# Graph attention over sorted edges with residual addition and layer normalization

A Trainium2 kernel in Tile, and a series of changes to it. Each change is traced through the code, then its result is given.

The kernel first builds two node tables in DRAM: `hr`, split into three bf16 pieces, and `hlx`, which holds `hl` beside `x`. A pipelined loop then walks 131 groups of at most 768 destination-sorted edges. GpSimd gathers source rows, TensorE does one-hot matmuls for scores and segment sums in PSUM, ScalarE does the exponentials, the square roots, most copies and the final scaling, and VectorE does most of the remaining elementwise work. A running shift and a carried row link each group to the next, and finished batches are normalized and stored in windows of 112 rows. Semaphores follow from the recorded reads and writes of pool tiles whose tags share slots, and a flag computed at the end selects `general_path` when the window assumptions fail.

## The reference

~~~python
import numpy as np
import jax
import jax.numpy as jnp
def _softmax(x, axis=-1):
    return jax.nn.softmax(x, axis=axis)
def _gelu(x):
    return jax.nn.gelu(x, approximate=True)
def _silu(x):
    return jax.nn.silu(x)
def _sigmoid(x):
    return jax.nn.sigmoid(x)
def _layernorm(x, axis=-1, eps=1e-05):
    m = jnp.mean(x, axis=axis, keepdims=True)
    v = jnp.var(x, axis=axis, keepdims=True)
    return (x - m) / jnp.sqrt(v + eps)
def _scatter_add(tgt, idx, src, axis=0):
    return tgt.at[idx].add(src)
def _segment_sum(src, seg, n):
    return jax.ops.segment_sum(src, seg, n)
kernel_name = 'mk_gnn_resnorm_d1_gnn_r8_120e50'
def setup_inputs(seed: int=0):
    np.random.seed(seed)
    _w = jnp.asarray
    def _rec_inputs():
        import jax
        import jax.numpy as jnp
        _gk = jax.random.key(seed)
        x = -0.000202 + 1 * jax.random.normal(jax.random.fold_in(_gk, 1), (6250, 128), jnp.float32)
        src = jax.random.randint(jax.random.fold_in(_gk, 2), (100000,), 0, 6250, jnp.int32)
        dst = jnp.minimum((6250 * jax.random.uniform(jax.random.fold_in(_gk, 3), (100000,)) ** 2.0).astype(jnp.int32), 49999)
        _o = jnp.argsort(dst, stable=True)
        src = src[_o]
        dst = dst[_o]
        edge_attr_128 = -8.16379e-05 + 0.999858 * jax.random.normal(jax.random.fold_in(_gk, 12), (100000, 128), jnp.float32)
        return (x, src, dst, edge_attr_128)
    x, src, dst, edge_attr_128 = _rec_inputs()
    def _L0_gnn_setup():
        import jax, jax.numpy as jnp
        import numpy as np
        N, E, D = (6250, 100000, 128)
        SLOPE = 0.2
        key = jax.random.key(seed)
        ks = jax.random.split(key, 8)
        x = jax.random.normal(ks[0], (N, D), dtype=jnp.float32)
        alpha = jax.random.normal(ks[1], (E, D), dtype=jnp.float32)
        Wl = jax.random.normal(ks[2], (D, D), dtype=jnp.float32) / np.sqrt(D).astype(np.float32)
        bl = jax.random.normal(ks[3], (D,), dtype=jnp.float32) * 0.01
        Wr = jax.random.normal(ks[4], (D, D), dtype=jnp.float32) / np.sqrt(D).astype(np.float32)
        br = jax.random.normal(ks[5], (D,), dtype=jnp.float32) * 0.01
        src = jax.random.randint(ks[6], (E,), 0, N, dtype=jnp.int64)
        dst = jax.random.randint(ks[7], (E,), 0, N, dtype=jnp.int64)
        return {'x': x, 'alpha': alpha, 'Wl': Wl, 'bl': bl, 'Wr': Wr, 'br': br, 'src': src, 'dst': dst}
    _L0_gnn_all = _L0_gnn_setup()
    _L0_gnn_in = {k: v for k, v in _L0_gnn_all.items() if k in ('Wl', 'bl', 'Wr', 'br')}
    del _L0_gnn_all
    return {'x': x, 'src': src, 'dst': dst, 'edge_attr_128': edge_attr_128, 'L0_gnn_Wl': _L0_gnn_in['Wl'], 'L0_gnn_bl': _L0_gnn_in['bl'], 'L0_gnn_Wr': _L0_gnn_in['Wr'], 'L0_gnn_br': _L0_gnn_in['br']}
def reference(x, src, dst, edge_attr_128, L0_gnn_Wl, L0_gnn_bl, L0_gnn_Wr, L0_gnn_br):
    import jax
    import jax.numpy as jnp
    def _L0_gnn_ref(x, alpha, Wl, bl, Wr, br, src, dst):
        import jax, jax.numpy as jnp
        import numpy as np
        N, E, D = (6250, 100000, 128)
        SLOPE = 0.2
        n_nodes = x.shape[0]
        hl = x @ Wl.T + bl
        hr = x @ Wr.T + br
        s = (jnp.take(hl, src, axis=0) + jnp.take(hr, dst, axis=0)) * alpha
        s = jnp.where(s >= 0, s, SLOPE * s)
        smax = jax.ops.segment_max(s, dst, num_segments=n_nodes)
        e = jnp.exp(s - jnp.take(smax, dst, axis=0))
        denom = jax.ops.segment_sum(e, dst, num_segments=n_nodes)
        att = e / jnp.take(denom, dst, axis=0)
        msg = jnp.take(x, src, axis=0) * att
        return jax.ops.segment_sum(msg, dst, num_segments=n_nodes)
    x = _layernorm(x + _L0_gnn_ref(x, edge_attr_128, L0_gnn_Wl, L0_gnn_bl, L0_gnn_Wr, L0_gnn_br, src, dst), axis=-1)
    return x
_drawn_inputs = setup_inputs
def setup_inputs(seed=0):
    import zlib
    import numpy as np
    out = dict(_drawn_inputs(seed))
    spreads = {}
    factors = {'L0_gnn_bl': 8.0, 'L0_gnn_br': 8.0}
    for name, (base, spread) in spreads.items():
        noise = np.random.default_rng([zlib.crc32(name.encode()), seed]).standard_normal(out[name].shape)
        drawn = base * np.exp(spread * noise) if base else spread * noise
        out[name] = jnp.asarray(drawn.astype(out[name].dtype))
    for name, factor in factors.items():
        out[name] = (out[name] * factor).astype(out[name].dtype)
    return out
~~~

## The kernel

This version passes the check below.

~~~python
from contextlib import ExitStack
import numpy as np
import concourse.bacc as bacc
import concourse.bass as bass
import concourse.tile as tile
from concourse import mybir
from concourse.bass_utils import run_bass_kernel_spmd
F32 = mybir.dt.float32
BF16 = mybir.dt.bfloat16
I32 = mybir.dt.int32
AF = mybir.ActivationFunctionType
OP = mybir.AluOpType
AX = mybir.AxisListType
ET = mybir.EngineType
D = 128
GE = 768
JT = GE // 128
HJ = 3
WIN = 112
AHEAD = 10
LOADS = 3
BMAX = 8
GX = 9
DECAY = 40.0
SL = WIN + 1
SLOPE = 0.2
EPS = 1e-5
TINY = 1e-30
DMIN = 1e-20
def groups_of(E):
    out, e, t = [], 0, 0
    while True:
        n = min(GE, E - e)
        J = -(-n // 128)
        out.append((e, -(-n // J), J, t))
        t += J
        if e + n >= E:
            return out, t
        e += GE - 1
def divisor(n, cap=128):
    return max(d for d in range(1, cap + 1) if n % d == 0)
def batches_of(G):
    ends, left = [], G
    tail = [1, 1, 2, 4]
    while tail and sum(tail) > G // 2:
        tail.pop()
    body = G - sum(tail)
    sizes = [BMAX] * (body // BMAX)
    if body % BMAX:
        sizes.append(body % BMAX)
    return sizes + tail[::-1]
def gnn_kernel(tc, x, xT, srcT, drow, dA, dB, gmeta, gcol, alpha, WlrT, bl, br, ident, iota, dseq, sseq, out):
    nc = tc.nc
    NPAD, E = x.shape[0], dA.shape[0] * dA.shape[1]
    N = out.shape[0] - WIN
    GR, T = groups_of(E)
    G = len(GR)
    NB = NPAD // 128
    Pc, Cc = dA.shape
    with ExitStack() as top:
        const = top.enter_context(tc.tile_pool(name="const", bufs=1))
        dram = top.enter_context(tc.tile_pool(name="dram", bufs=1, space=bass.MemoryType.DRAM))
        hr = dram.tile([NPAD, 3 * D], BF16, name="hr")
        idt = const.tile([128, 128], F32, name="idt")
        hlx = dram.tile([NPAD, 2 * D], F32, name="hlx")
        rel = dram.tile([G, GE], BF16, name="rel")
        wlr = const.tile([128, 2 * D], F32, name="wlr")
        wl = wlr[:, :D]
        ones = const.tile([128, 1], F32, name="ones")
        flag = const.tile([1, 1], I32, name="flag")
        with ExitStack() as ctx:
            gx = ctx.enter_context(tc.tile_pool(name="gx", bufs=AHEAD + 2))
            ld = ctx.enter_context(tc.tile_pool(name="ld", bufs=LOADS + 1))
            wk = ctx.enter_context(tc.tile_pool(name="wk", bufs=2))
            ps = ctx.enter_context(tc.tile_pool(name="ps", bufs=1, space=bass.MemoryType.PSUM))
            ctx.enter_context(tc.manual_schedule())
            src_sb = const.tile([128, T], I32, name="src_sb")
            nc.sync.dma_start(src_sb, srcT)
            XG, AL, DR, HW, XW = {}, {}, {}, {}, {}
            OHT, OH, XT, S, R, SUM, DT, NT, CP, SC, HS, TM = ({} for _ in range(12))
            def gather(g):
                e0, npg, J, t0 = GR[g]
                XG[g] = gx.tile([128, JT, 2 * D], F32, name="xg")
                for j in range(J):
                    o, i = (XG[g][:npg, j, D:], x) if g < GX else (XG[g][:npg, j, :], hlx)
                    nc.gpsimd.indirect_dma_start(
                        out=o, out_offset=None, in_=i,
                        in_offset=bass.IndirectOffsetOnAxis(ap=src_sb[:npg, t0 + j:t0 + j + 1], axis=0))
            for g in range(min(AHEAD, GX, G)):
                gather(g)
            gc = const.tile([128, -(-G // 128)], F32, name="gc")
            gci = const.tile([128, -(-G // 128)], I32, name="gci")
            nc.scalar.dma_start(gci, gcol)
            nc.vector.tensor_copy(gc, gci)
            nc.vector.memset(gc[0:1, 0:1], 0.0)
            for i in range(0, G, 128):
                n = min(128, G - i)
                di = wk.tile([128, GE], I32, name="di", bufs=1)
                nc.scalar.dma_start(di[:n], drow[i:i + n, :])
                do = wk.tile([128, GE], BF16, name="do", bufs=1)
                nc.vector.tensor_scalar(do[:n], di[:n], gc[:n, i // 128:i // 128 + 1], None, op0=OP.subtract)
                nc.scalar.dma_start(rel[i:i + n, :], do[:n])
            met = const.tile([128, 2, G], I32, name="met")
            nc.scalar.dma_start(met, bass.AP(tensor=gmeta.tensor, offset=gmeta.offset,
                                             ap=[[0, 128], [G, 2], [1, G]]))
            iop = const.tile([128, 1], F32, name="iop")
            nc.scalar.dma_start(iop, iota)
            nc.sync.dma_start(wlr, WlrT)
            bb = const.tile([128, 2, D], F32, name="bb")
            for i, b in enumerate((bl, br)):
                nc.scalar.dma_start(bb[:, i, :], bass.AP(tensor=b.tensor, offset=b.offset, ap=[[0, 128], [1, D]]))
            nc.scalar.dma_start(idt, ident)
            first, last = met[:, 0, :], met[:, 1, :]
            wf = const.tile([128, G], F32, name="wf")
            nc.vector.tensor_copy(wf, first)
            nc.vector.memset(wf[:, 0:1], 0.0)
            wi = const.tile([1, G], I32, name="wi")
            nc.vector.tensor_copy(wi, wf[0:1, :])
            scal = const.tile([128, G], F32, name="scal")
            nc.vector.tensor_copy(scal, iop.to_broadcast([128, G]))
            nc.vector.tensor_tensor(scal[0:1, :], last[0:1, :], wf[0:1, :], op=OP.subtract)
            nc.vector.memset(ones, 1.0)
            tiny = const.tile([128, 1], F32, name="tiny")
            nc.vector.memset(tiny, TINY)
            epsc = const.tile([128, 1], F32, name="epsc")
            nc.vector.memset(epsc, EPS)
            low = const.tile([SL, G], F32, name="low")
            bsum = const.tile([128, D], F32, name="bsum")
            nc.vector.tensor_add(bsum, bb[:, 0, :], bb[:, 1, :])
            idb = const.tile([128, 128], BF16, name="idb")
            nc.vector.tensor_copy(idb, idt)
            HWB, XWB = [], []
            for i in range(LOADS + 1):
                HWB.append(const.tile([SL, 3, D], BF16, name=f"hw{i}"))
                nc.vector.memset(HWB[i][0:1], 0.0)
            for i in range(LOADS + 5):
                XWB.append(const.tile([SL, D], F32, name=f"xw{i}"))
                nc.vector.memset(XWB[i][0:1], 0.0)
            CB = 4
            chunks = [(b, min(CB, NB - b)) for b in range(0, NB, CB)]
            xts, hb, hl, hh = {}, {}, {}, {}
            def table_load(i):
                b, k = chunks[i]
                xts[i] = wk.tile([128, CB * 128], F32, name="xts", tag="r", bufs=3)
                nc.sync.dma_start(xts[i][:, :k * 128], xT[:, b * 128:(b + k) * 128])
            def rows(i):
                b, k = chunks[i]
                return slice(b * 128, (b + k) * 128)
            for i in range(min(2, len(chunks))):
                table_load(i)
            for i in range(len(chunks) + 4):
                if i + 2 < len(chunks):
                    table_load(i + 2)
                if i < len(chunks):
                    b, k = chunks[i]
                    p = ps.tile([128, CB, D], F32, name="hs", bufs=2)
                    q = ps.tile([128, CB, D], F32, name="xtp", bufs=2)
                    for j in range(k):
                        nc.tensor.matmul(p[:, j], xts[i][:, j * 128:(j + 1) * 128], wlr[:, D:], start=True, stop=True)
                    for j in range(k):
                        nc.tensor.matmul(q[:, j], xts[i][:, j * 128:(j + 1) * 128], wl, start=True, stop=True)
                    hb[i] = wk.tile([128, CB, D], F32, name="hb", bufs=6)
                    nc.vector.tensor_tensor(hb[i][:, :k], p[:, :k], bsum[:, None, :].to_broadcast([128, k, D]),
                                            op=OP.add)
                n = len(chunks)
                if 0 <= i - 2 < n:
                    j, k = i - 2, chunks[i - 2][1]
                    nc.vector.tensor_tensor(hb[j][:, :k], hb[j][:, :k], hh[j][:, :k, 0, :], op=OP.subtract)
                if 0 <= i - 4 < n:
                    j, k = i - 4, chunks[i - 4][1]
                    nc.vector.tensor_tensor(hh[j][:, :k, 2, :], hb[j][:, :k], hh[j][:, :k, 1, :], op=OP.subtract)
                    nc.scalar.dma_start(hr[rows(j), :].rearrange("(k p) d -> p k d", p=128),
                                        hh[j][:, :k].rearrange("p k t d -> p k (t d)"))
                if 0 <= i - 1 < n:
                    j, k = i - 1, chunks[i - 1][1]
                    hh[j] = wk.tile([128, CB, 3, D], BF16, name="hh", tag="oh", bufs=5)
                    nc.scalar.activation(hh[j][:, :k, 0, :], hb[j][:, :k], AF.Copy)
                if 0 <= i - 3 < n:
                    j, k = i - 3, chunks[i - 3][1]
                    nc.scalar.activation(hh[j][:, :k, 1, :], hb[j][:, :k], AF.Copy)
                if i < n:
                    k = chunks[i][1]
                    hl[i] = wk.tile([128, CB, D], F32, name="hl", bufs=3)
                    nc.scalar.activation(hl[i][:, :k], q[:, :k], AF.Copy)
                    nc.sync.dma_start(hlx[rows(i), :D].rearrange("(k p) d -> p k d", p=128), hl[i][:, :k])
                    nc.sync.dma_start(hlx[rows(i), D:], x[rows(i), :])
            for g in range(GX, min(AHEAD, G)):
                gather(g)
            def loads(g):
                e0, npg, J, t0 = GR[g]
                AL[g] = ld.tile([128, JT, D], F32, name="al")
                nc.sync.dma_start(AL[g][:npg, :J, :], bass.AP(
                    tensor=alpha.tensor, offset=alpha.offset + e0 * D, ap=[[J * D, npg], [D, J], [1, D]]))
                DR[g] = ld.tile([128, GE], BF16, name="dr")
                nc.sync.dma_start(DR[g], bass.AP(tensor=rel.tensor, offset=rel.offset + g * GE, ap=[[0, 128], [1, GE]]))
            def win(g):
                return nc.values_load(wi[0:1, g:g + 1], engines=[ET.SP], min_val=0, max_val=N - 1,
                                      skip_runtime_bounds_check_because="dst holds node numbers")
            def windows(g):
                w = win(g)
                HW[g] = HWB[g % len(HWB)]
                nc.sync.dma_start(HW[g][1:SL].rearrange("p k d -> p (k d)"), hr[bass.ds(w, WIN), :])
                XW[g] = XWB[g % len(XWB)]
                nc.sync.dma_start(XW[g][1:SL], x[bass.ds(w, WIN), :])
            def halves(g):
                e0, npg, J, t0 = GR[g]
                return [(h, j0, min(HJ, J - j0)) for h, j0 in enumerate(range(0, J, HJ))]
            def onehot_rows(g):
                e0, npg, J, t0 = GR[g]
                OHT[g] = wk.tile([SL, GE], BF16, name="oht", bufs=3)
                n = npg * J
                nc.vector.tensor_scalar(OHT[g][:, :n], DR[g][:SL, :n], scal[:SL, g:g + 1], None, op0=OP.is_equal)
            def transposes(g):
                e0, npg, J, t0 = GR[g]
                OH[g] = wk.tile([128, JT, SL], F32, name="oh", tag="oh", bufs=5)
                if g < GX:
                    XT[g] = wk.tile([128, JT, 128], F32, name="xt", tag="xt")
                    for h, j0, k in halves(g):
                        p = ps.tile([128, HJ, 128], F32, name="xtp", bufs=2)
                        for j in range(k):
                            nc.tensor.transpose(p[:, j, :npg], XG[g][:npg, j0 + j, D:], idt[:npg, :npg])
                        nc.scalar.activation(XT[g][:, j0:j0 + k, :npg], p[:, :k, :npg], AF.Copy)
                q = ps.tile([128, JT, SL + 1], BF16, name="ohp")
                for j in range(J):
                    nc.tensor.transpose(q[:npg, j, :SL], OHT[g][:, j * npg:(j + 1) * npg], idb[:SL, :SL])
                nc.scalar.activation(OH[g][:npg, :J], q[:npg, :J, :SL], AF.Copy)
            def scores(g):
                e0, npg, J, t0 = GR[g]
                S[g] = wk.tile([128, JT, D], F32, name="s")
                for h, j0, k in halves(g):
                    p = ps.tile([128, HJ, D], F32, name="hs", bufs=2)
                    HS[g, h] = p
                    if g >= GX:
                        nc.tensor.matmul(p[:npg, :k, :], idt[:npg, :npg], XG[g][:npg, j0:j0 + k, :D],
                                         start=True, stop=False)
                    for j in range(k):
                        o = (j0 + j) * npg
                        if g < GX:
                            nc.tensor.matmul(p[:npg, j, :], XT[g][:, j0 + j, :npg], wl, start=True, stop=False)
                        for i in range(3):
                            nc.tensor.matmul(p[:npg, j, :], OHT[g][:, o:o + npg], HW[g][:, i, :],
                                             start=False, stop=(i == 2 and (g < GX or j == k - 1)))
            def times_alpha(g, h):
                e0, npg, J, t0 = GR[g]
                if h >= len(halves(g)):
                    return
                _, j0, k = halves(g)[h]
                m = wk.tile([128, 1], F32, name="m", bufs=4)
                nc.vector.tensor_tensor_reduce(
                    S[g][:npg, j0:j0 + k].rearrange("p j d -> p (j d)"),
                    HS[g, h][:npg, :k].rearrange("p j d -> p (j d)"),
                    AL[g][:npg, j0:j0 + k].rearrange("p j d -> p (j d)"),
                    scale=1.0, scalar=0.0 if h == 0 else TM[g][:npg], op0=OP.mult, op1=OP.max, accum_out=m[:npg])
                TM[g] = m
            def lrelu(g):
                e0, npg, J, t0 = GR[g]
                s = S[g][:npg, :J].rearrange("p j d -> p (j d)")
                nc.vector.scalar_tensor_tensor(s, s, SLOPE, s, op0=OP.mult, op1=OP.max)
            def group_max(g):
                e0, npg, J, t0 = GR[g]
                m = TM[g]
                TM[g] = ps.tile([128, 128], F32, name="tm")
                nc.tensor.transpose(TM[g][:, :npg], m[:npg].to_broadcast([npg, 128]), idt[:npg, :npg])
            TL = {}
            def shift0(g):
                npg = GR[g][1]
                TL[g] = wk.tile([128, 1], F32, name="tl")
                nc.vector.tensor_reduce(TL[g], TM[g][:, :npg], axis=AX.X, op=OP.max)
            def shift1(g):
                NT[g] = wk.tile([128, 1], F32, name="nt", bufs=3)
                if g == 0:
                    nc.vector.tensor_scalar(NT[g], TL[g], -1.0, None, op0=OP.mult)
                else:
                    nc.vector.tensor_scalar(NT[g], TL[g], CP[g], -1.0, op0=OP.max, op1=OP.mult)
            def shift2(g):
                if g + 1 < G:
                    CP[g + 1] = wk.tile([128, 1], F32, name="cp", bufs=3)
                    nc.vector.tensor_scalar(CP[g + 1], NT[g], -1.0, -DECAY, op0=OP.mult, op1=OP.add)
            def exps(g):
                e0, npg, J, t0 = GR[g]
                R[g] = wk.tile([128, JT, 2 * D], F32, name="r", tag="r", bufs=3)
                nc.scalar.activation(R[g][:npg, :J, :D], S[g][:npg, :J], AF.Exp, bias=NT[g][:npg], scale=1.0)
                if g > 0:
                    SC[g] = wk.tile([1, 1], F32, name="sc")
                    nc.scalar.activation(SC[g], NT[g - 1][0:1], AF.Exp, bias=NT[g][0:1], scale=-1.0)
            def weighted(g):
                e0, npg, J, t0 = GR[g]
                nc.vector.tensor_mul(R[g][:npg, :J, D:], R[g][:npg, :J, :D], XG[g][:npg, :J, D:])
            def sums(g, part):
                e0, npg, J, t0 = GR[g]
                js = list(range(J - 1, -1, -1))
                if part == 0:
                    SUM[g] = ps.tile([SL, 2 * D], F32, name="sum", bufs=2)
                for j in js[:J // 2] if part == 0 else js[J // 2:]:
                    nc.tensor.matmul(SUM[g], OH[g][:npg, j, :], R[g][:npg, j, :], start=(j == J - 1), stop=(j == 0))
            def carry(g):
                if g + 1 < G:
                    nc.scalar.activation(R[g + 1][0:1, 0, :], SUM[g][0:1, :], AF.Copy, scale=SC[g + 1])
                DT[g] = wk.tile([SL, D], F32, name="dt")
                nc.scalar.activation(DT[g], SUM[g][:, :D], AF.Identity, bias=tiny[:SL], scale=1.0)
                z = wk.tile([SL, D], F32, name="z", bufs=1)
                nc.scalar.activation(z, SUM[g][:, :D], AF.Exp, scale=-1.0 / DMIN, accum_out=low[:, g:g + 1])
            BT = {}
            bsz = batches_of(G)
            g0 = 0
            for bi, k in enumerate(bsz):
                for i in range(k):
                    BT[g0 + i] = (bi, i, k)
                g0 += k
            YB, MV, VV, RS, RD, ST = ({} for _ in range(6))
            def combine0(g):
                RD[g] = wk.tile([SL, D], F32, name="rd")
                nc.vector.reciprocal(RD[g], DT[g])
            def combine1(g):
                nc.vector.tensor_mul(RD[g], SUM[g][:, D:], RD[g])
            def combine2(g):
                bi, i, k = BT[g]
                if i == 0:
                    YB[bi] = wk.tile([SL, BMAX, D], F32, name="yb", bufs=4)
                    MV[bi] = wk.tile([SL, BMAX, 2], F32, name="mv", bufs=4)
                nc.vector.tensor_add(YB[bi][:, i, :], RD[g], XW[g])
            def combine3(g):
                bi, i, k = BT[g]
                ST[g] = wk.tile([SL, 6], F32, name="st")
                nc.vector.bn_stats(ST[g], YB[bi][:, i, :])
            def combine4(g):
                bi, i, k = BT[g]
                nc.vector.bn_aggr(MV[bi][:, i, :], ST[g])
            def rstd0(bi):
                k = bsz[bi]
                VV[bi] = wk.tile([SL, BMAX], F32, name="vv")
                nc.scalar.activation(VV[bi][:, :k], MV[bi][:, :k, 1], AF.Sqrt, bias=epsc[:SL], scale=1.0)
            def rstd1(bi):
                k = bsz[bi]
                RS[bi] = wk.tile([SL, 2, BMAX], F32, name="rs", bufs=4)
                nc.vector.reciprocal(RS[bi][:, 0, :k], VV[bi][:, :k])
                nc.vector.scalar_tensor_tensor(RS[bi][:, 1, :k], MV[bi][:, :k, 0], -1.0, RS[bi][:, 0, :k],
                                               op0=OP.mult, op1=OP.mult)
            def finish(g):
                bi, i, k = BT[g]
                o = wk.tile([SL, D], F32, name="o", bufs=3)
                nc.scalar.activation(o, YB[bi][:, i, :], AF.Identity, bias=RS[bi][:, 1, i:i + 1],
                                     scale=RS[bi][:, 0, i:i + 1])
                w = win(g)
                nc.sync.dma_start(out[bass.ds(w, WIN), :], o[1:SL])
            pending, todo0, todo1 = [], [], []
            for g in range(min(LOADS, G)):
                loads(g)
                windows(g)
            onehot_rows(0)
            chk = const.tile([128, 8], F32, name="chk")
            def checks():
                nc.vector.memset(chk, 0.0)
                da = wk.tile([Pc, Cc], I32, name="da", tag="xt")
                db = wk.tile([Pc, Cc], I32, name="db", tag="xt")
                nc.sync.dma_start(da, dA)
                nc.sync.dma_start(db, dB)
                junk = wk.tile([128, max(Cc, G)], F32, name="junk", bufs=1)
                nc.vector.scalar_tensor_tensor(junk[:Pc, :Cc], da, 1.0, db, op0=OP.mult,
                                               op1=OP.not_equal, accum_out=chk[:Pc, 0:1])
                nc.vector.scalar_tensor_tensor(junk[:Pc, :Cc], da, 1.0, db, op0=OP.mult,
                                               op1=OP.is_gt, accum_out=chk[:Pc, 1:2])
                nc.vector.scalar_tensor_tensor(junk[:1, :G], last[:1], -float(WIN - 1), wf[:1], op0=OP.add,
                                               op1=OP.is_gt, accum_out=chk[:1, 2:3])
                nc.vector.tensor_scalar(chk[:1, 3:4], wf[:1, G - 1:G], float(N - WIN), None, op0=OP.is_lt)
            for t in range(G + 4):
                a, c, d, e = t - 1, t - 2, t - 3, t - 4
                A, C, DD, EE = 0 <= a < G, 0 <= c < G, 0 <= d < G, 0 <= e < G
                if EE:
                    carry(e)
                for _ in range(1 if t < G - 24 else 2):
                    if pending:
                        finish(pending.pop(0))
                if A:
                    scores(a)
                    times_alpha(a, 0)
                if t + 1 < G:
                    onehot_rows(t + 1)
                if A:
                    times_alpha(a, 1)
                if t < G:
                    transposes(t)
                if DD:
                    sums(d, 0)
                if A:
                    group_max(a)
                if DD:
                    sums(d, 1)
                if C:
                    weighted(c)
                if EE:
                    combine0(e)
                if A:
                    lrelu(a)
                if EE:
                    combine1(e)
                if A:
                    shift0(a)
                if EE:
                    combine2(e)
                if A:
                    shift1(a)
                    exps(a)
                if EE:
                    combine3(e)
                if A:
                    shift2(a)
                for bi in todo1:
                    rstd1(bi)
                    g1 = sum(bsz[:bi + 1])
                    pending += range(g1 - bsz[bi], g1)
                todo1 = []
                for bi in todo0:
                    rstd0(bi)
                todo1, todo0 = todo0, []
                if EE:
                    combine4(e)
                    if BT[e][1] == BT[e][2] - 1:
                        todo0.append(BT[e][0])
                if t == G // 2:
                    checks()
                if t + AHEAD < G:
                    gather(t + AHEAD)
                if t + LOADS < G:
                    loads(t + LOADS)
                    windows(t + LOADS)
            for bi in todo0:
                rstd0(bi)
            for bi in todo1 + todo0:
                rstd1(bi)
                g1 = sum(bsz[:bi + 1])
                pending += range(g1 - bsz[bi], g1)
            while pending:
                finish(pending.pop(0))
            good = wk.tile([SL, G], F32, name="good", bufs=1)
            nc.vector.tensor_scalar(good, low, 0.5, None, op0=OP.is_lt)
            nc.vector.memset(good[0:1], 0.0)
            nc.vector.tensor_reduce(chk[:SL, 6:7], good, axis=AX.X, op=OP.add)
            pt = ps.tile([1, 8], F32, name="tm")
            nc.tensor.matmul(pt, ones, chk, start=True, stop=True)
            fl = const.tile([1, 8], F32, name="fl")
            nc.vector.tensor_copy(fl, pt)
            df = const.tile([1, 4], F32, name="df")
            nc.vector.tensor_scalar(df[:, 0:1], fl[:, 0:1], float(G), None, op0=OP.add)
            nc.vector.tensor_tensor(df[:, 1:2], df[:, 0:1], fl[:, 6:7], op=OP.not_equal)
            nc.vector.tensor_reduce(df[:, 2:3], fl[:, 1:4], axis=AX.X, op=OP.add)
            nc.vector.tensor_tensor(flag, df[:, 1:2], df[:, 2:3], op=OP.add)
        bad = nc.values_load(flag[0:1, 0:1], min_val=0, max_val=1 << 20, skip_runtime_bounds_check_because="only compared with zero")
        with tc.If(bad > 0):
            general_path(tc, x, alpha, dseq, sseq, hr, idt, wl, out)
def general_path(tc, x, alpha, dseq, sseq, hr, idt, wl, out):
    nc = tc.nc
    N, E = out.shape[0] - WIN, dseq.shape[0] * dseq.shape[1]
    P = dseq.shape[1]
    C = dseq.shape[0]
    NPAD = -(-N // 128) * 128
    with ExitStack() as ctx:
        tb = ctx.enter_context(tc.tile_pool(name="tb", bufs=1))
        wk = ctx.enter_context(tc.tile_pool(name="gwk", bufs=1))
        ps = ctx.enter_context(tc.tile_pool(name="gps", bufs=1, space=bass.MemoryType.PSUM))
        MX = tb.tile([128, NPAD], F32, name="MX")
        DN = tb.tile([128, NPAD, 2], F32, name="DN")
        nc.vector.memset(MX, -3.0e38)
        nc.vector.memset(DN, 0.0)
        def scores(i):
            ii = wk.tile([P, 2], I32, name="ii")
            nc.sync.dma_start(ii[:, 0:1], sseq[bass.ds(i, 1), :].rearrange("a p -> p a"))
            nc.sync.dma_start(ii[:, 1:2], dseq[bass.ds(i, 1), :].rearrange("a p -> p a"))
            dr = wk.tile([1, P], I32, name="gdr")
            nc.sync.dma_start(dr, dseq[bass.ds(i, 1), :])
            al = wk.tile([P, D], F32, name="gal")
            nc.sync.dma_start(al, alpha[bass.ds(i * P, P), :])
            xg = wk.tile([P, D], F32, name="gxg")
            nc.gpsimd.indirect_dma_start(out=xg, out_offset=None, in_=x,
                                         in_offset=bass.IndirectOffsetOnAxis(ap=ii[:, 0:1], axis=0))
            hg = wk.tile([P, 3, D], BF16, name="ghg")
            nc.gpsimd.indirect_dma_start(out=hg.rearrange("p k d -> p (k d)"), out_offset=None, in_=hr,
                                         in_offset=bass.IndirectOffsetOnAxis(ap=ii[:, 1:2], axis=0))
            p = ps.tile([128, P], F32, name="gp")
            nc.tensor.transpose(p, xg, idt[:P, :P])
            xt = wk.tile([128, P], F32, name="gxt")
            nc.vector.tensor_copy(xt, p)
            q = ps.tile([P, D], F32, name="gq")
            nc.tensor.matmul(q, xt, wl, start=True, stop=True)
            s = wk.tile([P, D], F32, name="gs")
            nc.vector.tensor_add(s, hg[:, 0, :], hg[:, 1, :])
            nc.vector.tensor_add(s, s, hg[:, 2, :])
            nc.vector.tensor_add(s, q, s)
            nc.vector.tensor_mul(s, s, al)
            nc.vector.scalar_tensor_tensor(s, s, SLOPE, s, op0=OP.mult, op1=OP.max)
            r = ps.tile([128, P], F32, name="gr")
            nc.tensor.transpose(r, s, idt[:P, :P])
            lt = wk.tile([128, P], F32, name="glt")
            nc.vector.tensor_copy(lt, r)
            return dr, xt, lt
        with tc.For_i(0, C, 1) as i:
            dr, xt, lt = scores(i)
            for e in range(P):
                d = nc.values_load(dr[0:1, e:e + 1], engines=[ET.DVE], min_val=0, max_val=N - 1,
                                   skip_runtime_bounds_check_because="dst holds node numbers")
                nc.vector.tensor_tensor(MX[:, bass.ds(d, 1)], MX[:, bass.ds(d, 1)], lt[:, e:e + 1], op=OP.max)
        with tc.For_i(0, C, 1) as i:
            dr, xt, lt = scores(i)
            ex = wk.tile([128, P, 2], F32, name="gex")
            for e in range(P):
                d = nc.values_load(dr[0:1, e:e + 1], engines=[ET.DVE], min_val=0, max_val=N - 1,
                                   skip_runtime_bounds_check_because="dst holds node numbers")
                nc.vector.tensor_tensor(lt[:, e:e + 1], lt[:, e:e + 1], MX[:, bass.ds(d, 1)], op=OP.subtract)
            nc.scalar.activation(ex[:, :, 0], lt, AF.Exp)
            nc.vector.tensor_mul(ex[:, :, 1], ex[:, :, 0], xt)
            for e in range(P):
                d = nc.values_load(dr[0:1, e:e + 1], engines=[ET.DVE], min_val=0, max_val=N - 1,
                                   skip_runtime_bounds_check_because="dst holds node numbers")
                nc.vector.tensor_tensor(DN[:, bass.ds(d, 1), :], DN[:, bass.ds(d, 1), :], ex[:, e:e + 1, :], op=OP.add)
        eps = wk.tile([128, 1], F32, name="geps")
        nc.vector.memset(eps, EPS)
        for b in range(0, N, 128):
            n = min(128, N - b)
            m = wk.tile([128, 128], F32, name="gm")
            nc.vector.tensor_scalar(m[:, :n], DN[:, b:b + n, 0], TINY, None, op0=OP.max)
            nc.vector.reciprocal(m[:, :n], m[:, :n])
            nc.vector.tensor_mul(m[:, :n], m[:, :n], DN[:, b:b + n, 1])
            p = ps.tile([128, D], F32, name="gp2")
            nc.tensor.transpose(p[:n], m[:, :n], idt)
            xr = wk.tile([128, D], F32, name="gxr")
            nc.sync.dma_start(xr[:n], x[b:b + n, :])
            nc.vector.tensor_add(xr[:n], xr[:n], p[:n])
            st = wk.tile([128, 6], F32, name="gst")
            mv = wk.tile([128, 2], F32, name="gmv")
            nc.vector.bn_stats(st[:n], xr[:n])
            nc.vector.bn_aggr(mv[:n], st[:n])
            nc.scalar.activation(mv[:n, 1:2], mv[:n, 1:2], AF.Sqrt, bias=eps[:n], scale=1.0)
            nc.vector.reciprocal(mv[:n, 1:2], mv[:n, 1:2])
            nc.vector.tensor_scalar(xr[:n], xr[:n], mv[:n, 0:1], mv[:n, 1:2], op0=OP.subtract, op1=OP.mult)
            nc.sync.dma_start(out[b:b + n, :], xr[:n])
def layout(x, src, dst, edge_attr_128, L0_gnn_Wl, L0_gnn_bl, L0_gnn_Wr, L0_gnn_br):
    x, src, dst, alpha, Wl, bl, Wr, br = (
        np.asarray(v) for v in (x, src, dst, edge_attr_128, L0_gnn_Wl, L0_gnn_bl, L0_gnn_Wr, L0_gnn_br))
    N, E = x.shape[0], src.shape[0]
    GR, T = groups_of(E)
    NPAD = -(-(N + WIN) // 128) * 128
    G = len(GR)
    ER = max(GR[-1][0] + GR[-1][1] * GR[-1][2], E)
    srcT = np.zeros((128, T), src.dtype)
    drow = np.full((G, GE), -1, dst.dtype)
    for g, (e0, npg, J, t0) in enumerate(GR):
        n = npg * J
        pad = np.zeros(n, src.dtype)
        m = min(n, E - e0)
        pad[:m] = src[e0:e0 + m]
        srcT[:npg, t0:t0 + J] = pad.reshape(npg, J)
        pad = np.full(n, -1, dst.dtype)
        pad[:m] = dst[e0:e0 + m]
        drow[g, :n] = pad.reshape(npg, J).T.reshape(-1)
    first = dst[[e0 for e0, _, _, _ in GR]]
    last = dst[[min(e0 + npg * J, E) - 1 for e0, npg, J, _ in GR]]
    gcol = np.zeros((128, -(-G // 128)), dst.dtype)
    for g in range(G):
        gcol[g % 128, g // 128] = first[g]
    if ER > E:
        alpha = np.concatenate([alpha, np.zeros((ER - E, D), alpha.dtype)])
    Pc = divisor(E)
    xp = np.zeros((NPAD, D), x.dtype)
    xp[:N] = x
    c = np.ascontiguousarray
    return dict(
        x=xp, xT=c(xp.T), srcT=srcT, drow=drow,
        dA=c(dst.reshape(Pc, -1)), dB=c(np.append(dst[1:], dst[-1:]).reshape(Pc, -1)),
        gmeta=c(np.stack([first, last])), gcol=gcol,
        alpha=c(alpha), WlrT=c(np.concatenate([Wl.T, Wr.T], axis=1)), bl=c(bl.reshape(1, D)), br=c(br.reshape(1, D)),
        ident=np.eye(128, dtype=np.float32), iota=np.arange(-1, 127, dtype=np.float32).reshape(128, 1),
        dseq=c(dst.reshape(-1, Pc)), sseq=c(src.reshape(-1, Pc)))
def kernel(**inputs):
    arrays = layout(**inputs)
    nc = bacc.Bacc("TRN2", target_bir_lowering=False, num_devices=1)
    args = [nc.dram_tensor(f"in_{n}", v.shape, mybir.dt.from_np(v.dtype), kind="ExternalInput").ap()
            for n, v in arrays.items()]
    N = inputs["x"].shape[0]
    out = nc.dram_tensor("out", (N + WIN, D), F32, kind="ExternalOutput").ap()
    with tile.TileContext(nc) as tc:
        gnn_kernel(tc, *args, out)
    r = run_bass_kernel_spmd(nc, [{f"in_{n}": v for n, v in arrays.items()}], core_ids=[0])
    return r.results[0]["out"][:N]
~~~

## The check

Each version is built for the chip and then run in the instruction-level simulator with its race detector on. The run must end, and the outputs must be finite and agree with the reference within bounds. A version can fail by a data race (a PSUM bank conflict among them), a semaphore race, a deadlock, NaN or inf, wrong values, a read of memory that it has not written, or a refusal by the build. The simulator fills memory that was never written with NaN and refuses most reads of bytes that still belong to an earlier tile. Tile gives a tile its slot at its first write; tiles of one tag take their slots in the order in which the code first writes them, while other ready work may be reordered; a deadlock over slots is found when the kernel is built.

## Change 1, to the kernel above

~~~diff
--- before.py
+++ after.py
@@ -75,7 +75,9 @@
             ps = ctx.enter_context(tc.tile_pool(name="ps", bufs=1, space=bass.MemoryType.PSUM))
             ctx.enter_context(tc.manual_schedule())
             src_sb = const.tile([128, T], I32, name="src_sb")
-            nc.sync.dma_start(src_sb, srcT)
+            TX = GR[min(AHEAD, GX, G) - 1][3] + GR[min(AHEAD, GX, G) - 1][2]
+            src_x = const.tile([128, TX], I32, name="src_x")
+            nc.sync.dma_start(src_x, srcT[:, :TX])
             XG, AL, DR, HW, XW = {}, {}, {}, {}, {}
             OHT, OH, XT, S, R, SUM, DT, NT, CP, SC, HS, TM = ({} for _ in range(12))
             def gather(g):
@@ -83,11 +85,13 @@
                 XG[g] = gx.tile([128, JT, 2 * D], F32, name="xg")
                 for j in range(J):
                     o, i = (XG[g][:npg, j, D:], x) if g < GX else (XG[g][:npg, j, :], hlx)
+                    ix = src_x if t0 + j < TX else src_sb
                     nc.gpsimd.indirect_dma_start(
                         out=o, out_offset=None, in_=i,
-                        in_offset=bass.IndirectOffsetOnAxis(ap=src_sb[:npg, t0 + j:t0 + j + 1], axis=0))
+                        in_offset=bass.IndirectOffsetOnAxis(ap=ix[:npg, t0 + j:t0 + j + 1], axis=0))
             for g in range(min(AHEAD, GX, G)):
                 gather(g)
+            nc.sync.dma_start(src_sb, srcT)
             gc = const.tile([128, -(-G // 128)], F32, name="gc")
             gci = const.tile([128, -(-G // 128)], I32, name="gci")
             nc.scalar.dma_start(gci, gcol)
~~~

The change loads the first TX index columns into a new tile src_x for the early gathers and moves the full load of src_sb to after those gathers are issued. Two things are to be checked: whether every column that gather reads through src_x lies within its TX columns, and whether the load of src_sb is ordered ahead of every gather that reads src_sb.

`GE` is 768, so each of the first groups has `J` = 6 and `t0` = 6g. `min(AHEAD, GX, G)` is 9, and `GR[8]` gives `TX` = 48 + 6 = 54. Groups 0 to 8 use columns 0 to 53, so `ix = src_x if t0 + j < TX else src_sb` picks `src_x` for every early gather. The slice `srcT[:, :TX]` starts at column 0, so column `t0 + j` holds the same indices in both tiles. The load of `src_x` precedes these gathers in the code, and each gather waits for its completion.

Group 9 has `t0` = 54, so it and every later group read `src_sb`. Their first call is in `for g in range(GX, min(AHEAD, G)):`, after the table loop and so after `nc.sync.dma_start(src_sb, srcT)`. That load is the recorded writer of all 783 columns, and each of these gathers waits for its full completion. No gather placed ahead of the load touches `src_sb`. Both places hold. The extra tile costs 216 bytes per partition, 224 once padded, which raises the four SBUF pools from 208640 to 208864 bytes, inside the roughly 208 KiB that the Trainium skill's SBUF page gives as usable.

Verdict: it passes the check.

Result: the version passed the check.

## Change 2, to the kernel above

~~~diff
--- before.py
+++ after.py
@@ -214,7 +214,7 @@
                 e0, npg, J, t0 = GR[g]
                 OH[g] = wk.tile([128, JT, SL], F32, name="oh", tag="oh", bufs=5)
                 if g < GX:
-                    XT[g] = wk.tile([128, JT, 128], F32, name="xt", tag="xt")
+                    XT[g] = wk.tile([128, JT, 128], F32, name="xt")
                     for h, j0, k in halves(g):
                         p = ps.tile([128, HJ, 128], F32, name="xtp", bufs=2)
                         for j in range(k):
@@ -349,16 +349,15 @@
                 windows(g)
             onehot_rows(0)
             chk = const.tile([128, 8], F32, name="chk")
+            ab = const.tile([Pc, 2, Cc], I32, name="ab")
             def checks():
                 nc.vector.memset(chk, 0.0)
-                da = wk.tile([Pc, Cc], I32, name="da", tag="xt")
-                db = wk.tile([Pc, Cc], I32, name="db", tag="xt")
-                nc.sync.dma_start(da, dA)
-                nc.sync.dma_start(db, dB)
+                nc.sync.dma_start(ab[:, 0, :], dA)
+                nc.sync.dma_start(ab[:, 1, :], dB)
                 junk = wk.tile([128, max(Cc, G)], F32, name="junk", bufs=1)
-                nc.vector.scalar_tensor_tensor(junk[:Pc, :Cc], da, 1.0, db, op0=OP.mult,
+                nc.vector.scalar_tensor_tensor(junk[:Pc, :Cc], ab[:, 0, :], 1.0, ab[:, 1, :], op0=OP.mult,
                                                op1=OP.not_equal, accum_out=chk[:Pc, 0:1])
-                nc.vector.scalar_tensor_tensor(junk[:Pc, :Cc], da, 1.0, db, op0=OP.mult,
+                nc.vector.scalar_tensor_tensor(junk[:Pc, :Cc], ab[:, 0, :], 1.0, ab[:, 1, :], op0=OP.mult,
                                                op1=OP.is_gt, accum_out=chk[:Pc, 1:2])
                 nc.vector.scalar_tensor_tensor(junk[:1, :G], last[:1], -float(WIN - 1), wf[:1], op0=OP.add,
                                                op1=OP.is_gt, accum_out=chk[:1, 2:3])
~~~

The change takes da and db out of the slots tagged xt and loads dA and dB into the two halves of a new const tile ab. Two things are to be checked: whether the pools still fit in SBUF with ab held for the whole kernel, and whether both halves of ab have landed before the comparisons in checks read them.

`divisor(E)` for 100000 edges gives `Pc` = 125 and `Cc` = 800, so `ab` takes 2 × 800 × 4 = 6400 bytes per partition. It sits in `const`, which is opened first and held to the end. With tiles padded to 32 bytes, `const` grows from 17184 to 23584 bytes. `gx` holds 12 × 6144 = 73728 and `ld` holds 4 × (3072 + 1536) = 18432, which makes 115744 in front of `wk`.

In `wk`, removing `da` and `db` only shrinks two `xt` slots from 3200 to 3072 bytes. The pool still needs 99040: `r` 18432, `yb` 16384, `oh` 15360, `hb` 12288 and 36576 for the rest. The total is 214784. The Trainium skill's SBUF page leaves about 208 KiB, 212992 bytes, after the descriptor scratch. The version it starts from needed 208640; this one cannot place `wk`.

On the second place, both loads of `ab` precede the two comparisons in the code, so the comparisons would wait for them. The build ends at the pool before that matters.

Verdict: the build refuses it.

Result: the version was refused by the build.

~~~text
ValueError: Not enough space for pool "wk" with 96.71875 kb per partition, max_allocated=0 in MemoryType.SB. There was 94.8125 kb per partition left
  Pool allocated at kernel.py:74
  line 580, in kernel: gnn_kernel(tc, *args, out)
  line 60, in gnn_kernel: with ExitStack() as top:
~~~

## Change 3, to the kernel above

~~~diff
--- before.py
+++ after.py
@@ -332,7 +332,7 @@
                 nc.scalar.activation(VV[bi][:, :k], MV[bi][:, :k, 1], AF.Sqrt, bias=epsc[:SL], scale=1.0)
             def rstd1(bi):
                 k = bsz[bi]
-                RS[bi] = wk.tile([SL, 2, BMAX], F32, name="rs", bufs=4)
+                RS[bi] = wk.tile([SL, 2, BMAX], F32, name="rs", bufs=3)
                 nc.vector.reciprocal(RS[bi][:, 0, :k], VV[bi][:, :k])
                 nc.vector.scalar_tensor_tensor(RS[bi][:, 1, :k], MV[bi][:, :k, 0], -1.0, RS[bi][:, 0, :k],
                                                op0=OP.mult, op1=OP.mult)
~~~

The change lowers the slot count of the rs tiles, which rstd1 writes and finish reads, from four to three. Two things are to be checked: whether every finish that reads RS[bi] stands in the code ahead of the rstd1 that needs its slot, and whether the short last batches, with the rstd1 calls after the main loop, never need more than three live RS tiles.

`combine4` closes a batch with last group e in trip e + 4, `rstd0` follows in trip e + 5 and `rstd1` in trip e + 6. With G = 131, `batches_of` gives fifteen batches of 8, then 3, 4, 2, 1 and 1. For full batch b, `rstd1` stands in trip 8b + 13. Where batch b + 1 is full too, its eight `finish` calls stand at the head of trips up to 8b + 21, ahead of the next `rstd1` in that same trip. Where batch b + 3 is full too, its `rstd1`, which needs the slot, comes sixteen trips later still.

From t = 107 two `finish` calls run per trip, so batches 12, 13 and 14 are finished by trips 113, 121 and 129, ahead of the `rstd1` calls of batches 15, 16 and 17. Batch 15 has its `rstd1` in trip 128 and its last `finish` in trip 131. Batch 16 has them in trips 132 and 134. Batch 17 gets its `rstd1` in trip 134, after that trip's `finish` calls.

After the loop, `rstd1` runs for batches 18 and 19 before group 127 is finished. Batches 17, 18 and 19 are then live: exactly three. Batches 18 and 19 follow 15 and 16 in their slots, whose readers all stand earlier, so no wait closes a circle.

Verdict: it passes the check.

Result: the version passed the check.

## Change 4, to the kernel above

~~~diff
--- before.py
+++ after.py
@@ -290,7 +290,7 @@
                 e0, npg, J, t0 = GR[g]
                 js = list(range(J - 1, -1, -1))
                 if part == 0:
-                    SUM[g] = ps.tile([SL, 2 * D], F32, name="sum", bufs=2)
+                    SUM[g] = ps.tile([SL, 2 * D], F32, name="xtp" if g >= G - 2 else "sum", bufs=2)
                 for j in js[:J // 2] if part == 0 else js[J // 2:]:
                     nc.tensor.matmul(SUM[g], OH[g][:npg, j, :], R[g][:npg, j, :], start=(j == J - 1), stop=(j == 0))
             def carry(g):
~~~

The change places the SUM tiles of the last two groups in the PSUM slots tagged xtp instead of those tagged sum. Two things are to be checked: whether all earlier xtp tiles, from the table build and from transposes, have been read for the last time before sums writes there, and whether a SUM tile fits the bank of an xtp slot.

The table build makes one `xtp` tile per chunk, 13 in all, each read by `nc.scalar.activation(hl[i][:, :k], q[:, :k], AF.Copy)`. `transposes` makes two per group under `if g < GX:`, so 18 more, the last in trip t = 8, each read by the copy into `XT[g]`. `sums(g, 0)` stands in trip g + 3, which is 132 for group 129 and 133 for group 130. A slot's release depends on all accessors of its old tile, so the first matmul waits for those ScalarE copies. They stand at least 124 trips earlier and need nothing from the last groups.

A `SUM` tile is [113, 256] in F32, 1024 bytes per partition, and a bank holds 2048. All three users state `bufs=2`, so the tag agrees and the tags still add up to 2 + 2 + 1 + 1 + 2 = 8 banks. The `start=(j == J - 1)` matmul clears written bits over a whole bank, as the Trainium skill's PSUM page states. Each slot is its own bank, so no other open sum is disturbed.

Verdict: it passes the check.

Result: the version passed the check.

## Change 5, to the kernel above

~~~diff
--- before.py
+++ after.py
@@ -148,7 +148,7 @@
                 return slice(b * 128, (b + k) * 128)
             for i in range(min(2, len(chunks))):
                 table_load(i)
-            for i in range(len(chunks) + 4):
+            for i in range(len(chunks) + 2):
                 if i + 2 < len(chunks):
                     table_load(i + 2)
                 if i < len(chunks):
@@ -159,26 +159,23 @@
                         nc.tensor.matmul(p[:, j], xts[i][:, j * 128:(j + 1) * 128], wlr[:, D:], start=True, stop=True)
                     for j in range(k):
                         nc.tensor.matmul(q[:, j], xts[i][:, j * 128:(j + 1) * 128], wl, start=True, stop=True)
-                    hb[i] = wk.tile([128, CB, D], F32, name="hb", bufs=6)
+                    hb[i] = wk.tile([128, CB, D], F32, name="hb", bufs=4)
                     nc.vector.tensor_tensor(hb[i][:, :k], p[:, :k], bsum[:, None, :].to_broadcast([128, k, D]),
                                             op=OP.add)
-                n = len(chunks)
-                if 0 <= i - 2 < n:
-                    j, k = i - 2, chunks[i - 2][1]
-                    nc.vector.tensor_tensor(hb[j][:, :k], hb[j][:, :k], hh[j][:, :k, 0, :], op=OP.subtract)
-                if 0 <= i - 4 < n:
-                    j, k = i - 4, chunks[i - 4][1]
-                    nc.vector.tensor_tensor(hh[j][:, :k, 2, :], hb[j][:, :k], hh[j][:, :k, 1, :], op=OP.subtract)
-                    nc.scalar.dma_start(hr[rows(j), :].rearrange("(k p) d -> p k d", p=128),
-                                        hh[j][:, :k].rearrange("p k t d -> p k (t d)"))
-                if 0 <= i - 1 < n:
-                    j, k = i - 1, chunks[i - 1][1]
-                    hh[j] = wk.tile([128, CB, 3, D], BF16, name="hh", tag="oh", bufs=5)
-                    nc.scalar.activation(hh[j][:, :k, 0, :], hb[j][:, :k], AF.Copy)
-                if 0 <= i - 3 < n:
-                    j, k = i - 3, chunks[i - 3][1]
-                    nc.scalar.activation(hh[j][:, :k, 1, :], hb[j][:, :k], AF.Copy)
-                if i < n:
+                for j, f in ((i - 1, 0), (i - 2, 1)):
+                    if not 0 <= j < len(chunks):
+                        continue
+                    k = chunks[j][1]
+                    if f == 0:
+                        hh[j] = wk.tile([128, CB, 3, D], BF16, name="hh", tag="oh", bufs=4)
+                    nc.scalar.activation(hh[j][:, :k, f, :], hb[j][:, :k], AF.Copy)
+                    if f == 0:
+                        nc.vector.tensor_tensor(hb[j][:, :k], hb[j][:, :k], hh[j][:, :k, 0, :], op=OP.subtract)
+                    else:
+                        nc.vector.tensor_tensor(hh[j][:, :k, 2, :], hb[j][:, :k], hh[j][:, :k, 1, :], op=OP.subtract)
+                        nc.scalar.dma_start(hr[rows(j), :].rearrange("(k p) d -> p k d", p=128),
+                                            hh[j][:, :k].rearrange("p k t d -> p k (t d)"))
+                if i < len(chunks):
                     k = chunks[i][1]
                     hl[i] = wk.tile([128, CB, D], F32, name="hl", bufs=3)
                     nc.scalar.activation(hl[i][:, :k], q[:, :k], AF.Copy)
@@ -416,22 +413,27 @@
                 if EE:
                     combine4(e)
                     if BT[e][1] == BT[e][2] - 1:
-                        todo0.append(BT[e][0])
-                if t == G // 2:
-                    checks()
+                        pending += range(e - BT[e][2] + 1, e + 1)
                 if t + AHEAD < G:
                     gather(t + AHEAD)
                 if t + LOADS < G:
                     loads(t + LOADS)
                     windows(t + LOADS)
-            for bi in todo0:
-                rstd0(bi)
-            for bi in todo1 + todo0:
-                rstd1(bi)
-                g1 = sum(bsz[:bi + 1])
-                pending += range(g1 - bsz[bi], g1)
             while pending:
                 finish(pending.pop(0))
+            chk = const.tile([128, 8], F32, name="chk")
+            nc.vector.memset(chk, 0.0)
+            ab = const.tile([Pc, 2, Cc], I32, name="ab")
+            nc.sync.dma_start(ab[:, 0, :], dA)
+            nc.sync.dma_start(ab[:, 1, :], dB)
+            junk = wk.tile([128, max(Cc, G)], F32, name="junk", bufs=1)
+            nc.vector.scalar_tensor_tensor(junk[:Pc, :Cc], ab[:, 0, :], 1.0, ab[:, 1, :], op0=OP.mult,
+                                           op1=OP.not_equal, accum_out=chk[:Pc, 0:1])
+            nc.vector.scalar_tensor_tensor(junk[:Pc, :Cc], ab[:, 0, :], 1.0, ab[:, 1, :], op0=OP.mult,
+                                           op1=OP.is_gt, accum_out=chk[:Pc, 1:2])
+            nc.vector.scalar_tensor_tensor(junk[:1, :G], last[:1], -float(WIN - 1), wf[:1], op0=OP.add,
+                                           op1=OP.is_gt, accum_out=chk[:1, 2:3])
+            nc.vector.tensor_scalar(chk[:1, 3:4], wf[:1, G - 1:G], float(N - WIN), None, op0=OP.is_lt)
             good = wk.tile([SL, G], F32, name="good", bufs=1)
             nc.vector.tensor_scalar(good, low, 0.5, None, op0=OP.is_lt)
             nc.vector.memset(good[0:1], 0.0)
~~~

The change shortens the table-build pipeline with fewer hb and hh buffers, queues finished batches straight into pending, and moves the checks to after the main loop. Two things are to be checked: whether the hh and OH tiles that share tag oh are consistent in their slot count, and whether RS[bi] has been created and written before finish reads it.

The table loop now asks for `hh[j]` with `tag="oh", bufs=4`. `transposes` is untouched and asks for `OH[g]` with `tag="oh", bufs=5`. Both come from the pool `wk`, and tiles of one tag share one set of slots, so a tag can have only one count. The table loop comes first and fixes the tag at 4. In trip t = 0 of the main loop, `transposes(0)` opens with the `OH[g]` request for 5. The two counts contradict each other, and the build is refused at that line.

`RS[bi]` is created only in `rstd1`. Its calls in the main loop walk `todo1`, which is filled from `todo0`. The diff replaced the append to `todo0` with `pending += range(e - BT[e][2] + 1, e + 1)` and removed the calls after the loop, so `rstd1` never runs. This is a second fault: batch 0 enters `pending` in trip 11, and `finish(0)` in trip 12 would look up `RS[0]` in an empty dictionary. The slot conflict lies twelve trips earlier, so it is met first.

Verdict: the build refuses it.

Result: the version was refused by the build.

~~~text
AssertionError: In a pool, same tags must have the same bufs, align_bytes and offset, but bufs 5 != 4 or align_bytes 32 != 32 or offset None != None for oh
  line 583, in kernel: gnn_kernel(tc, *args, out)
  line 379, in gnn_kernel: transposes(t)
  line 212, in transposes: OH[g] = wk.tile([128, JT, SL], F32, name="oh", tag="oh", bufs=5)
~~~

## Change 6, to the kernel above

~~~diff
--- before.py
+++ after.py
@@ -290,7 +290,7 @@
                 e0, npg, J, t0 = GR[g]
                 js = list(range(J - 1, -1, -1))
                 if part == 0:
-                    SUM[g] = ps.tile([SL, 2 * D], F32, name="sum", bufs=2)
+                    SUM[g] = ps.tile([SL, 2 * D], F32, name="xtp" if G - 3 <= g < G - 1 else "sum", bufs=2)
                 for j in js[:J // 2] if part == 0 else js[J // 2:]:
                     nc.tensor.matmul(SUM[g], OH[g][:npg, j, :], R[g][:npg, j, :], start=(j == J - 1), stop=(j == 0))
             def carry(g):
~~~

The change places the SUM tiles of groups G - 3 and G - 2 in the PSUM slots tagged xtp and leaves the last group's tile under sum. Two things are to be checked: whether the xtp slots are released by their earlier users before sums writes them, and whether the sum slot that group G - 1 takes has been read by carry and combine1 beforehand.

`transposes` allocates `xtp` tiles only under `if g < GX:`, so its last two are the two halves of group 8, in trip t = 8. Their only readers are the ScalarE copies into `XT[g]` right after the transposes. The table build's `q` tiles are older and were read by the copies into `hl[i]`. `sums(g, 0)` stands in trip g + 3, so groups 128 and 129 first write their tiles in trips 131 and 132. Those matmuls wait for copies that depend on nothing late, and two tiles meet two slots. A tile of 113 rows by 256 F32 takes 1024 of a bank's 2048 bytes.

Under `sum` the sequence now ends 126, 127, 130. With two slots, group 130 follows group 126. `SUM[126]` is read by `carry(126)` and `combine1(126)`, both in trip 130, and the first matmul of group 130 stands in trip 133. The recorded readers precede that write by three trips, so the wait clears. `carry(129)` reads its sum from `xtp` at the head of trip 133 and fills row 0 of `R[130]` before `sums(130, 0)`, so the chain is intact.

Verdict: it passes the check.

Result: the version passed the check.
